# A change to a kernel

A Trainium2 kernel in raw Bass. Each change is traced through the code before it is run; then its result is given, and at the end why.

## The inputs

The reference program's inputs, by name, type and shape:

~~~text
x: float32 [32, 128, 128]
ctx_1024: float32 [32, 128, 128]
L0_xattn_Wq: float32 [128, 128]
L0_xattn_bq: float32 [128]
L0_xattn_Wk: float32 [128, 128]
L0_xattn_bk: float32 [128]
L0_xattn_Wv: float32 [128, 128]
L0_xattn_bv: float32 [128]
L0_xattn_Wo: float32 [128, 128]
L0_xattn_bo: float32 [128]
L0_ffn_conf_w: float32 [8, 128]
L0_ffn_conf_b: float32 [8]
L0_ffn_gate_w: float32 [8, 512, 128]
L0_ffn_up_w: float32 [8, 512, 128]
L0_ffn_down_w: float32 [8, 128, 512]
L0_ffn_wealth: float32 [8]
~~~

## The kernel

This version passes the check below. Parts that the changes do not touch are left out, as marked.

~~~python
from contextlib import ExitStack
import concourse.bass as bass
from concourse import mybir
ALU = mybir.AluOpType
ACT = mybir.ActivationFunctionType
# ... lines 6 to 12 stand in the diff
def attention_moe_kernel(nc, x, ctx_in, Wq, bq, Wk, bk, Wv, bv, Wo, bo,
                         conf_w, conf_b, gate_w, up_w, down_w, wealth, out):
    NB, L, D = x.shape
    E, I, _ = gate_w.shape
    H, HD = 16, D // 16
    UB = 4
    UNITS = NB // UB
    UT = UB * L
    CH = 64
    NCH = UB * L // CH
# ... lines 23 to 28 stand in the diff
            return ctx.enter_context(nc.sbuf_tensor(name, shape, dt))
        def sem(name):
            return ctx.enter_context(nc.semaphore(name))
        ident = sb("ident", [P, P])
# ... lines 33 to 36 left out
        ones = sb("ones", [P, P])
# ... lines 38 to 40 left out
        iota8 = sb("iota8", [P, E])
# ... lines 42 to 44 left out
        bq_one, bk_one = sb("bq_one", [P, 1]), sb("bk_one", [P, 1])
# ... lines 46 to 49 left out
        x_all = sb("x_all", [P, NB, P])
# ... lines 51 to 68 left out
        rZ = [sb(f"rZ{i}", [P, UT]) for i in range(2)]
        Pm = sb("Pm", [P, 4, UT])
        oT = sb("oT", [P, UT])
        stats2 = sb("stats2", [P, UB, 6])
# ... lines 73 to 82 stand in the diff
        top = sb("top", [P, UB, 8])
# ... lines 84 to 99 stand in the diff
        const_dve = sem("const_dve")
# ... lines 101 to 134 left out
        stats2_done = sem("stats2_done")
        mv2_done = sem("mv2_done")
        ve2_done = sem("ve2_done")
        rstd2_done = sem("rstd2_done")
# ... lines 139 to 146 stand in the diff
        router = sem("router")
# ... lines 148 to 170 stand in the diff
                run(i * 2 + 1, 1)
                run(i * 2 + 2, 0)
            run(UNITS - 1, (UNITS - 1) % 2)
        class Units:
            def __init__(self, engine, body):
# ... lines 176 to 181 stand in the diff
            return isinstance(u, int) and u == UNITS - 1
        @block.sync
        def _(sp):
            def load_unit(u, par):
                if not (isinstance(u, int) and u < 2):
                    sp.wait_ge(x_loaded[par], 16 * ((u - par) // 2) if isinstance(u, int) else 16 * (u // 2))
# ... lines 188 to 204 left out
            for dst, src in ((bq_c, bq), (bk_c, bk)):
                sp.dma_start(dst[:], src.unsqueeze(1)).then_inc(const_loaded, 16)
# ... lines 207 to 209 left out
            with sp.Fori(0, (UNITS - 2) // 2) as i:
# ... lines 211 to 221 stand in the diff
            def made(ins):
                ins.then_inc(const_made, 1)
                n_made[0] += 1
                pool.wait_ge(const_made, n_made[0])
# ... lines 226 to 234 left out
            ones_h = ones[:, 0:H].rearrange("p (r j) -> p r j", r=RG)
            made(pool.affine_select(headsel[:], ones_h, [[-4 * HD, RG], [-HD, 4]], ALU.is_ge, 0.0, base=0, channel_multiplier=1))
            made(pool.affine_select(headsel[:], headsel[:], [[4 * HD, RG], [HD, 4]], ALU.is_ge, 0.0, base=HD - 1, channel_multiplier=-1))
            bd = blockdiag[:].rearrange("p (h k) -> p h k", h=H)
# ... lines 239 to 245 stand in the diff
                pool.wait_ge(ve_done, u + 1)
                pool.tensor_tensor(rs[:], ve[:], minus_half[:], ALU.pow).then_inc(rs_done, 1)
            def front(u):
                rstd(mv1_done, mv1, ve1, ve1_done, rstd1, rstd1_done, u)
# ... lines 250 to 269 stand in the diff
                act.wait_ge(w_ps, 3 * u + m + 1)
                act.activation(w_hi[:, bass.ds(u * (3 * I) + m * I, I)], bank[2 + m % 2][:], ACT.Copy, scale=WSCALE).then_inc(whi_done, 1)
            def front_copies(u, par):
                act.wait_ge(xT_ps, u + 1)
                act.activation(xT[:], bank[0][:], ACT.Copy).then_inc(xT_copied, 1)
# ... lines 275 to 279 left out
            def front_exp(u, par):
                for m, (ps, ready, bneg) in enumerate(((bank[0], q_ps, bq_neg), (bank[1], k_ps, bk_neg))):
                    act.wait_ge(ready, u + 1)
                    act.activation(neg[:, m, :], ps[:], ACT.Relu, bias=bneg[:], scale=-1.0).then_inc(neg_done, 1)
                    act.wait_ge(neg_done, 2 * u + m + 1)
                    act.activation(expn[:, m, :], neg[:, m, :], ACT.Exp, scale=-1.0).then_inc(exp_done, 1)
# ... lines 286 to 326 stand in the diff
                for b in range(UB):
                    dve.bn_stats(st[:, b, :], x_all[:, bass.ds(u * UB + b, 1), :].rearrange("p o d -> p (o d)")).then_inc(st_done, 1)
            def aggregate(mv, st, mv_done):
                for b in range(UB):
                    dve.bn_aggr(mv[:, b, :], st[:, b, :]).then_inc(mv_done, 1)
# ... lines 332 to 335 left out
            def wait_x1(u):
                dve.wait_ge(x1_done, u + 1)
            def wait_stats2(u):
                dve.wait_ge(stats2_done, UB * (u + 1))
# ... lines 340 to 380 left out
            def front_state(u, par):
                dve.wait_ge(state_ps, u + 1)
                dve.tensor_tensor(state[par][:], bank[1][:].rearrange("p (b k) -> p b k", b=UB),
                                  blockdiag[:].unsqueeze(1).to_broadcast([P, UB, P]), ALU.mult).then_inc(state_done, 1)
            def mask_scores(u, t):
                dve.wait_ge(scores_ps, NBLK * u + t + 1)
                if t >= 4:
                    dve.wait_ge(av_done, NBLK * u + t - 3)
                dve.tensor_tensor(Pm[:, t % 4, :].rearrange("p (n t) -> p n t", t=CH),
                                  bank[4 + t % 2][:].rearrange("p (n t) -> p n t", t=CH),
                                  causal[:].unsqueeze(1).to_broadcast([P, UT // CH, CH]), ALU.mult).then_inc(p_done, 1)
            def tail_o(u, par):
                dve.wait_ge(av_done, NBLK * (u + 1))
                dve.wait_ge(rz_done, u + 1)
                dve.tensor_tensor(oT[:], bank[6][:], rZ[par][:], ALU.mult).then_inc(o_done, 1)
            def tail_x1(u):
                dve.wait_ge(ao_ps, u + 1)
# ... lines 398 to 421 stand in the diff
                done(dve.tensor_tensor(bids[:], conf_e[:], wealth_b[:].unsqueeze(1).to_broadcast([P, UB, E]), ALU.mult))
                dve.memset(carrier[:], 0.0)
                for b in range(UB):
                    dve.max(top[:, b, :], bids[:, b, :]).then_inc(top_done, 1)
# ... lines 426 to 501 stand in the diff
                dve.tensor_scalar(b_n[:], b_c[:], -1.0, None, ALU.mult).then_inc(const_dve, 1)
                dve.tensor_scalar(b_1[:], b_c[:], 1.0, None, ALU.add).then_inc(const_dve, 1)
            dve.tensor_reduce(headmask[:], headsel[:].rearrange("p r j -> p j r"), AX_X, ALU.add).then_inc(const_dve, 1)
            dve.wait_ge(confT_ps, 1)
            dve.tensor_copy(confT[:], bank[7][:, 0:E]).then_inc(const_dve, 1)
# ... lines 507 to 510 left out
            aggregate(mv1, stats1, mv1_done)
            front_norm(0, 0)
            front_qk(0, 0)
# ... lines 514 to 519 stand in the diff
            wait_x1(UNITS - 1)
# ... lines 521 to 542 stand in the diff
                if m == 0:
                    pe.wait_ge(w_loaded[par], 48 * (u // 2) + 48)
                    if not first(u):
# ... lines 546 to 548 left out
                for c in range(IC):
                    ins = pe.transpose(bank[2 + m % 2][:, c * P:(c + 1) * P], w_raw[par][:, m, c * P:(c + 1) * P], ident[:])
                ins.then_inc(w_ps, 1)
            def front_transposes(u, par):
# ... lines 553 to 555 left out
                for b in range(UB):
                    ins = pe.transpose(bank[0][:, b * L:(b + 1) * L], xhat[:, b, :], ident[:])
# ... lines 558 to 561 left out
                for b in range(UB):
                    ins = pe.transpose(bank[1][:, b * L:(b + 1) * L], ctx_s[par][:, b, :], ident[:])
                ins.then_inc(cT_ps, 1)
            def front_project(u, par):
# ... lines 566 to 573 left out
                for c in range(NCH):
                    ins = pe.matmul(bank[2 + c // 4][:, (c % 4) * P:(c % 4 + 1) * P], cT[:, c, :, :], Wv_s[:], start=True, stop=True)
                ins.then_inc(v_ps, 1)
            def front_ktok(u, par):
                pe.wait_ge(qk_done, 2 * u + 2)
                for b in range(UB):
                    ins = pe.transpose(bank[0][:, b * P:(b + 1) * P], kT[:, b * L:(b + 1) * L], ident[:])
                ins.then_inc(ktok_ps, 1)
            def front_state(u, par):
                pe.wait_ge(ktok_copied, u + 1)
                pe.wait_ge(vexp_done, 10 * (u + 1))
                for b in range(UB):
                    ins = pe.matmul(bank[1][:, b * P:(b + 1) * P], Ktok[:, b, :], Vtok[:, b, :], start=True, stop=True)
                ins.then_inc(state_ps, 1)
            def scores(u, par, t):
# ... lines 589 to 596 left out
                for n in range(4):
                    c = bb * 4 + n
                    for j in range(2):
                        ins = pe.matmul(bank[4 + t % 2][:, (n * 2 + j) * CH:(n * 2 + j + 1) * CH],
# ... lines 601 to 603 left out
            def values(u, par, t):
# ... lines 605 to 614 left out
                for n in range(4):
                    c = bb * 4 + n
                    for j in range(2):
                        ins = pe.matmul(bank[6][rows, c * CH:(c + 1) * CH], Vexp[par][:, c, r, j, :],
                                        Pm[:, t % 4, (n * 2 + j) * CH:(n * 2 + j + 1) * CH],
                                        start=False, stop=(j == 1), skip_group_check=True)
                ins.then_inc(av_done, 1)
# ... lines 622 to 676 stand in the diff
            front_transposes(0, 0)
# ... lines 678 to 724 stand in the diff
def kernel(**inputs):
# ... lines 726 to 740 left out
~~~

## The check

Each version is built for the chip and then run in the instruction-level simulator with its race detector on. The run must end, and the outputs must be finite and agree with the reference within bounds. A version can fail by a data race, a semaphore race, a deadlock, NaN or inf, wrong values, a read of memory that it has not written, or a refusal by the build. The simulator fills memory that was never written with NaN and refuses most reads of bytes that still belong to an earlier tile.

## Change 1, to the kernel above

~~~diff
--- before.py
+++ after.py
@@ -6,7 +6,9 @@
 AX_X = mybir.AxisListType.X
 F32 = mybir.dt.float32
 F16 = mybir.dt.float16
+BF16 = mybir.dt.bfloat16
 U32 = mybir.dt.uint32
+I32 = mybir.dt.int32
 P = 128
 WSCALE = 64.0
 EPS = 1e-5
@@ -23,6 +25,12 @@
     RG = 4
     NBLK = 2 * RG
     IC = I // P
+    TOP = 2
+    NT = NB * L
+    REGION = NT + P
+    ROW = 2 * D + 4
+    TILES = NT * TOP // P + E
+    FAR = 4.0 * NT
     assert L == P and D == P and E == UNITS and HD == 8 and L == 2 * CH
     with ExitStack() as ctx:
         def sb(name, shape, dt=F32):
@@ -73,10 +81,8 @@
         mv2 = sb("mv2", [P, UB, 2])
         ve2 = sb("ve2", [P, UB])
         rstd2 = sb("rstd2", [P, UB])
-        x2hat = sb("x2hat", [P, UB, P])
+        x2hat = [sb(f"x2hat{i}", [P, UB, P]) for i in range(2)]
         x2T = sb("x2T", [P, UT])
-        x2hi = sb("x2hi", [P, NB * L], F16)
-        x2lo = sb("x2lo", [P, NB * L], F16)
         conf = sb("conf", [P, UB, E])
         conf_e = sb("conf_e", [P, UB, E])
         bids = sb("bids", [P, UB, E])
@@ -84,16 +90,55 @@
         topi = sb("topi", [P, UB, 8], U32)
         vdiff = sb("vdiff", [P, UB])
         vexp = sb("vexp", [P, UB])
-        wts = sb("wts", [P, 2, UB])
-        hot = sb("hot", [P, 2, UB, E])
-        comb = sb("comb", [P, NB, E])
+        wts = sb("wts", [P, UB])
+        hot = sb("hot", [P, TOP, UB, E])
+        chosen = sb("chosen", [P, UB, E], BF16)
+        chosen_sum = sb("chosen_sum", [P, E])
+        before = sb("before", [P, E], BF16)
+        earlier = sb("earlier", [P, P], BF16)
+        ones_b = sb("ones_b", [P, P], BF16)
+        region = sb("region", [P, E])
+        rank = sb("rank", [P, UB, E])
+        place = sb("place", [P, TOP, UB, E])
+        rows_to = sb("rows_to", [P, TOP, UB], U32)
+        pair_id = sb("pair_id", [P, UB, TOP])
+        unit_ids = sb("unit_ids", [P, UB, TOP])
+        unit_start = sb("unit_start", [P, UB, TOP])
+        row_buf = sb("row_buf", [P, UB, TOP, ROW], F16)
+        pad_row = sb("pad_row", [P, ROW], F16)
+        ident_h = sb("ident_h", [P, P], F16)
+        tile_no = sb("tile_no", [1, TILES])
+        count = sb("count", [1, E])
+        pad_at = sb("pad_at", [1, E], I32)
+        blocks_u = sb("blocks_u", [1, E], U32)
+        blocks_s = sb("blocks_s", [1, E], U32)
+        blocks = sb("blocks", [1, E])
+        blocks_to = sb("blocks_to", [1, E])
+        passed = sb("passed", [1, TILES, E])
+        passed_blocks = sb("passed_blocks", [1, TILES, E])
+        tile_expert = sb("tile_expert", [1, TILES])
+        tile_start = sb("tile_start", [1, TILES])
+        tile_row = sb("tile_row", [1, TILES])
+        row_at = sb("row_at", [1, TILES], I32)
+        col_at = sb("col_at", [1, TILES], I32)
         w_raw = [sb(f"w_raw{i}", [P, 3, IC * P]) for i in range(2)]
         w_hi = sb("w_hi", [P, E * 3 * IC * P], F16)
         w_lo = sb("w_lo", [P, E * 3 * IC * P], F16)
+        xg = sb("xg", [P, 4, ROW], F16)
+        xgT = sb("xgT", [P, 2, 2 * P], F16)
+        y_to = sb("y_to", [P, 4], U32)
+        y_scale = sb("y_scale", [P, 4])
         silu = sb("silu", [P, 2, UT])
+        silu_warm = sb("silu_warm", [P, 1])
         hid = sb("hid", [P, 2, UT])
         hid_hi = sb("hid_hi", [P, 2, UT], F16)
         hid_lo = sb("hid_lo", [P, 2, UT], F16)
+        y_sb = sb("y_sb", [P, 4, P])
+        BACK = UNITS // 2 * UB * TOP * P
+        y_back = [w[:, 0:2 * BACK].bitcast(F32).rearrange("p (u b s d) -> p u b s d", u=UNITS // 2, b=UB, s=TOP)
+                  for w in (w_hi, w_lo)]
+        by_expert = nc.dram_tensor("by_expert", (E * REGION + P, ROW), F16, kind="Internal").ap()
+        by_token = nc.dram_tensor("by_token", (NT * TOP, D), F32, kind="Internal").ap()
         bank = [ctx.enter_context(nc.psum_tensor(f"bank{i}", [P, 512], F32)) for i in range(8)]
         const_loaded = sem("const_loaded")
         const_made = sem("const_made")
@@ -139,8 +184,10 @@
         x2hat_done = sem("x2hat_done")
         x2T_ps = sem("x2T_ps")
         x2T_copied = sem("x2T_copied")
-        x2hi_done = sem("x2hi_done")
-        x2lo_done = sem("x2lo_done")
+        row_hi_done = sem("row_hi_done")
+        row_lo_done = sem("row_lo_done")
+        row_id_done = sem("row_id_done")
+        id_next = sem("id_next")
         lg_ps = sem("lg_ps")
         lg_done = sem("lg_done")
         lg_exp = sem("lg_exp")
@@ -148,23 +195,43 @@
         top_done = sem("top_done")
         vdiff_done = sem("vdiff_done")
         vexp_act = sem("vexp_act")
+        weights_done = sem("weights_done")
+        rank_ps = sem("rank_ps")
+        placing = sem("placing")
+        before_done = sem("before_done")
+        rows_to_done = sem("rows_to_done")
+        dispatched = sem("dispatched")
+        padded = sem("padded")
+        count_ps = sem("count_ps")
+        pad_at_done = sem("pad_at_done")
+        table = sem("table")
         w_ps = sem("w_ps")
         whi_done = sem("whi_done")
         wlo_done = sem("wlo_done")
-        gu_ps = sem("gu_ps")
+        xg_loaded = [sem(f"xg_loaded{i}") for i in range(4)]
+        xgT_ps = sem("xgT_ps")
+        xgT_copied = sem("xgT_copied")
+        y_to_done = sem("y_to_done")
+        gate_ps = sem("gate_ps")
+        up_ps = sem("up_ps")
         silu_done = sem("silu_done")
         hid_done = sem("hid_done")
         hi_done = sem("hi_done")
         lo_done = sem("lo_done")
-        hid_used = sem("hid_used")
         y_ps = sem("y_ps")
-        acc_done = sem("acc_done")
+        y_done = sem("y_done")
+        y_stored = [sem(f"y_stored{i}") for i in range(4)]
+        y_loaded = [sem(f"y_loaded{i}") for i in range(UNITS)]
+        sum_done = sem("sum_done")
+        out_done = sem("out_done")
         stored = sem("stored")
         block = ctx.enter_context(nc.Block())
         x_tok = x.rearrange("b t d -> t b d")
         ctx_tok = ctx_in.rearrange("b t d -> t b d")
         out_tok = out.rearrange("b t d -> t b d")
-        N_MADE = 13
+        N_LOADS = 11
+        TABLE = 15
+        N_MADE = 24
         def steady(run):
             run(0, 0)
             with run.engine.Fori(0, (UNITS - 2) // 2) as i:
@@ -176,6 +243,18 @@
                 self.engine, self.body = engine, body
             def __call__(self, u, par):
                 self.body(u, par)
+        def tiles(engine, step, ahead=0):
+            for i in range(4):
+                step(i, i)
+            with engine.Fori(0, TILES // 4 - 2) as n:
+                for k in range(4):
+                    step(n * 4 + (4 + k), k)
+            for i in range(TILES - 4, TILES + ahead):
+                step(i, i % 4)
+        def at_least(i, n):
+            return not isinstance(i, int) or i >= n
+        def before_end(i, n=TILES):
+            return not isinstance(i, int) or i < n
         def first(u):
             return isinstance(u, int) and u == 0
         def last(u):
@@ -211,11 +290,31 @@
                 for par in range(2):
                     load_unit(i * 2 + 2 + par, par)
                     load_w(i * 2 + 2 + par, par)
-            with sp.Fori(0, UNITS) as g:
-                sp.wait_ge(acc_done, (E - 1) * UNITS * UB + UB * (g + 1))
-                sp.dma_start(out_tok[:, bass.ds(g * UB, UB), :], x_all[:, bass.ds(g * UB, UB), :]).then_inc(stored, 16)
+            sp.wait_ge(const_made, N_MADE)
+            sp.dma_start(by_expert[E * REGION:E * REGION + P, :], pad_row[:]).then_inc(padded, 16)
+            sp.wait_ge(pad_at_done, 1)
+            for e in range(E):
+                at = sp.value_load(pad_at[0:1, e:e + 1], min_val=e * REGION, max_val=e * REGION + NT)
+                sp.dma_start(by_expert[bass.ds(at, P), :], pad_row[:]).then_inc(padded, 16)
+            sp.wait_ge(padded, 16 * (E + 1))
+            sp.wait_ge(table, TABLE)
+            def load_tile(i, k):
+                at = sp.value_load(row_at[0:1, bass.ds(i, 1)], min_val=0, max_val=E * REGION)
+                if at_least(i, 4):
+                    sp.wait_ge(xgT_ps, i - 3)
+                    sp.wait_ge(y_to_done, 2 * (i - 3))
+                sp.wait_ge(dispatched, 16 * NB * TOP)
+                sp.dma_start(xg[:, k, :], by_expert[bass.ds(at, P), :]).then_inc(xg_loaded[k], 16)
+            tiles(sp, load_tile)
+            for k in range(4):
+                sp.wait_ge(y_stored[k], 16 * (TILES // 4))
+            back = by_token.rearrange("(u b t s) d -> u t b s d", u=UNITS, b=UB, s=TOP)
+            for u in range(UNITS):
+                sp.dma_start(y_back[u % 2][:, u // 2], back[u]).then_inc(y_loaded[u], 16)
+            for u in range(UNITS):
+                sp.wait_ge(out_done, u + 1)
+                sp.dma_start(out_tok[:, bass.ds(u * UB, UB), :], x_all[:, bass.ds(u * UB, UB), :]).then_inc(stored, 16)
             sp.wait_ge(stored, 16 * UNITS)
-        N_LOADS = 11
         @block.gpsimd
         def _(pool):
             n_made = [0]
@@ -239,7 +338,20 @@
             made(pool.affine_select(bd, ones[:].rearrange("p (h k) -> p h k", h=H), [[-HD, H], [0, HD]], ALU.is_ge, 0.0, base=0, channel_multiplier=1))
             made(pool.affine_select(bd, bd, [[HD, H], [0, HD]], ALU.is_ge, 0.0, base=HD - 1, channel_multiplier=-1))
             made(pool.iota(iota8[:], [[1, E]], base=0, channel_multiplier=0, allow_small_or_imprecise_dtypes=True))
+            made(pool.tensor_copy(ident_h[:], ident[:]))
+            made(pool.memset(ones_b[:], 1.0))
+            made(pool.affine_select(earlier[:], ones_b[:], [[1, P]], ALU.is_gt, 0.0, base=0, channel_multiplier=-1))
+            made(pool.iota(region[:], [[REGION, E]], base=0, channel_multiplier=0, allow_small_or_imprecise_dtypes=True))
+            made(pool.iota(pair_id[:], [[TOP * L, UB], [1, TOP]], base=0, channel_multiplier=TOP, allow_small_or_imprecise_dtypes=True))
+            made(pool.iota(tile_no[:], [[1, TILES]], base=0, channel_multiplier=0, allow_small_or_imprecise_dtypes=True))
+            made(pool.memset(before[:], 0.0))
+            made(pool.memset(unit_ids[:], float(TOP * UT)))
+            made(pool.memset(unit_start[:], 0.0))
+            pad_f = pad_row[:].bitcast(F32)
+            made(pool.memset(pad_f, 0.0))
+            made(pool.memset(pad_f[:, D + 1:D + 2], FAR))
             pool.wait_ge(const_loaded, 16 * N_LOADS)
+            pool.wait_ge(const_made, N_MADE)
             def rstd(mv_done, mv, ve, ve_done, rs, rs_done, u):
                 pool.wait_ge(mv_done, UB * (u + 1))
                 pool.tensor_tensor(ve[:], mv[:, :, 1], eps[:], ALU.add).then_inc(ve_done, 1)
@@ -250,20 +362,50 @@
                 pool.wait_ge(xhat_done, UB * (u + 1))
                 xu = x_all[:, bass.ds(u * UB, UB), :]
                 pool.tensor_tensor(xu, xu, bo_b[:].unsqueeze(1).to_broadcast([P, UB, P]), ALU.add).then_inc(xb_done, 1)
-            def tail(u):
+            row_f = row_buf[:].rearrange("p b s r -> p (b s r)").bitcast(F32).rearrange("p (b s r) -> p b s r", b=UB, s=TOP)
+            def tail(u, par):
                 rstd(mv2_done, mv2, ve2, ve2_done, rstd2, rstd2_done, u)
+                pool.wait_ge(row_hi_done, u + 1)
+                for s in range(TOP):
+                    pool.tensor_tensor(row_buf[:, :, s, D:2 * D], x2hat[par][:], row_buf[:, :, s, 0:D], ALU.subtract).then_inc(row_lo_done, 1)
+                if not first(u):
+                    pool.wait_ge(id_next, u)
+                pool.tensor_tensor(row_f[:, :, :, D + 1], pair_id[:], unit_start[:], ALU.add).then_inc(row_id_done, 1)
+            def dispatch(u):
+                pool.wait_ge(row_lo_done, TOP * (u + 1))
+                pool.wait_ge(weights_done, TOP * (u + 1))
+                pool.wait_ge(rows_to_done, u + 1)
+                pool.wait_ge(row_id_done, u + 1)
+                pool.tensor_tensor(unit_start[:], unit_start[:], unit_ids[:], ALU.add).then_inc(id_next, 1)
+                for b in range(UB):
+                    for s in range(TOP):
+                        pool.indirect_dma_start(by_expert, bass.IndirectOffsetOnAxis(ap=rows_to[:, s, b:b + 1], axis=0),
+                                                row_buf[:, b, s, :], None).then_inc(dispatched, 16)
             def body(u, par):
                 if not last(u):
                     front(u + 1)
                 if not first(u):
-                    tail(u - 1)
+                    tail(u - 1, 1 - par)
+                    dispatch(u - 1)
             front(0)
             steady(Units(pool, body))
-            tail(UNITS - 1)
-            with pool.Fori(0, E * UNITS) as n:
-                for c in range(IC):
-                    pool.wait_ge(hi_done, IC * n + c + 1)
-                    pool.tensor_tensor(hid_lo[:, c % 2, :], hid[:, c % 2, :], hid_hi[:, c % 2, :], ALU.subtract).then_inc(lo_done, 1)
+            tail(UNITS - 1, (UNITS - 1) % 2)
+            dispatch(UNITS - 1)
+            xg_f = xg[:].rearrange("p k r -> p (k r)").bitcast(F32).rearrange("p (k r) -> p k r", k=4)
+            def tile_step(i, k):
+                if at_least(i, 2):
+                    pool.wait_ge(y_done, i - 1)
+                if before_end(i):
+                    pool.wait_ge(xg_loaded[k], 16 * (i // 4) + 16)
+                    if at_least(i, 4):
+                        pool.wait_ge(y_stored[k], 16 * (i // 4))
+                    pool.tensor_tensor(y_scale[:, k:k + 1], xg_f[:, k, D:D + 1], ones[:, 0:1], ALU.mult).then_inc(y_to_done, 1)
+                    pool.tensor_copy(y_to[:, k:k + 1], xg_f[:, k, D + 1:D + 2]).then_inc(y_to_done, 1)
+                if at_least(i, 2):
+                    kk = (k - 2) % 4
+                    pool.indirect_dma_start(by_token, bass.IndirectOffsetOnAxis(ap=y_to[:, kk:kk + 1], axis=0),
+                                            y_sb[:, kk, :], None, bounds_check=NT * TOP - 1, oob_is_err=False).then_inc(y_stored[kk], 16)
+            tiles(pool, tile_step, 2)
         @block.scalar
         def _(act):
             def weights(u, m):
@@ -286,41 +428,60 @@
             def front_ktok(u, par):
                 act.wait_ge(ktok_ps, u + 1)
                 act.activation(Ktok[:].rearrange("p b d -> p (b d)"), bank[0][0:CH, :], ACT.Copy).then_inc(ktok_copied, 1)
-            def tail_x2(u):
+            def tail_x2(u, par):
                 act.wait_ge(x2T_ps, u + 1)
                 act.activation(x2T[:], bank[7][:], ACT.Copy).then_inc(x2T_copied, 1)
-                act.activation(x2hi[:, bass.ds(u * UT, UT)], bank[7][:], ACT.Copy).then_inc(x2hi_done, 1)
-            def tail_router(u):
+                if not first(u):
+                    act.wait_ge(dispatched, 16 * UB * TOP * u)
+                act.activation(row_buf[:, :, :, 0:D], x2hat[par][:].unsqueeze(2).to_broadcast([P, UB, TOP, D]), ACT.Copy).then_inc(row_hi_done, 1)
+            def tail_exp1(u):
                 act.wait_ge(lg_done, u + 1)
                 act.activation(conf_e[:], conf[:], ACT.Exp, scale=-1.0).then_inc(lg_exp, 1)
+            def tail_exp2(u):
                 act.wait_ge(vdiff_done, u + 1)
                 act.activation(vexp[:], vdiff[:], ACT.Exp).then_inc(vexp_act, 1)
             def body(u, par):
                 weights(u, 0)
                 weights(u, 1)
+                if not last(u):
+                    front_copies(u + 1, 1 - par)
                 weights(u, 2)
-                if not last(u):
-                    front_copies(u + 1, 1 - par)
+                if not first(u):
+                    tail_x2(u - 1, 1 - par)
+                if not last(u):
                     front_exp(u + 1, 1 - par)
                 if not first(u):
-                    tail_x2(u - 1)
+                    tail_exp1(u - 1)
                 if not last(u):
                     front_ktok(u + 1, 1 - par)
                 if not first(u):
-                    tail_router(u - 1)
+                    tail_exp2(u - 1)
             act.wait_ge(const_dve, 6)
             front_copies(0, 0)
             front_exp(0, 0)
             front_ktok(0, 0)
             steady(Units(act, body))
-            tail_x2(UNITS - 1)
-            tail_router(UNITS - 1)
-            with act.Fori(0, E * UNITS) as n:
-                for c in range(IC):
-                    act.wait_ge(gu_ps, IC * n + c + 1)
-                    act.activation(silu[:, c % 2, :], bank[c % 2][:], ACT.Silu, scale=1.0 / WSCALE).then_inc(silu_done, 1)
-                    act.wait_ge(hid_done, IC * n + c + 1)
-                    act.activation(hid_hi[:, c % 2, :], hid[:, c % 2, :], ACT.Copy).then_inc(hi_done, 1)
+            tail_x2(UNITS - 1, (UNITS - 1) % 2)
+            tail_exp1(UNITS - 1)
+            tail_exp2(UNITS - 1)
+            def tile_step(i, k):
+                if before_end(i):
+                    act.wait_ge(gate_ps, i + 1)
+                    if at_least(i, 2):
+                        act.wait_ge(hid_done, i - 1)
+                    act.activation(silu[:, k % 2, :], bank[k % 2][:], ACT.Silu, scale=1.0 / WSCALE).then_inc(silu_done, 1)
+                if at_least(i, 2):
+                    kk = (k - 2) % 4
+                    act.wait_ge(y_ps, i - 1)
+                    act.wait_ge(y_to_done, 2 * (i - 1))
+                    if at_least(i, 6):
+                        act.wait_ge(y_stored[kk], 16 * ((i - 2) // 4))
+                    act.activation(y_sb[:, kk, :], bank[6 + k % 2][:, 0:P], ACT.Copy, scale=y_scale[:, kk:kk + 1]).then_inc(y_done, 1)
+                if before_end(i):
+                    act.wait_ge(hid_done, i + 1)
+                    act.activation(hid_hi[:, k % 2, :], hid[:, k % 2, :], ACT.Copy).then_inc(hi_done, 1)
+            act.activation(silu_warm[:], bq_one[:], ACT.Silu)
+            tiles(act, tile_step, 2)
         @block.vector
         def _(dve):
             def stats(u, st, st_done):
@@ -398,24 +559,23 @@
                 dve.wait_ge(xb_done, u + 1)
                 xu = x_all[:, bass.ds(u * UB, UB), :]
                 dve.tensor_tensor(xu, bank[7][:].rearrange("p (b d) -> p b d", b=UB), xu, ALU.add).then_inc(x1_done, 1)
-            def tail_norm(u):
+            def tail_norm(u, par):
                 dve.wait_ge(rstd2_done, u + 1)
                 for b in range(UB):
-                    dve.tensor_scalar(x2hat[:, b, :], x_all[:, bass.ds(u * UB + b, 1), :].rearrange("p o d -> p (o d)"),
+                    dve.tensor_scalar(x2hat[par][:, b, :], x_all[:, bass.ds(u * UB + b, 1), :].rearrange("p o d -> p (o d)"),
                                       mv2[:, b, 0:1], rstd2[:, b:b + 1], ALU.subtract, ALU.mult).then_inc(x2hat_done, 1)
-            def tail_lo(u):
-                dve.wait_ge(x2hi_done, u + 1)
-                dve.tensor_tensor(x2lo[:, bass.ds(u * UT, UT)], bank[7][:], x2hi[:, bass.ds(u * UT, UT)], ALU.subtract).then_inc(x2lo_done, 1)
-            ROUTER = 15
-            def tail_router(u):
-                step = [ROUTER * u]
-                def done(ins):
-                    ins.then_inc(router, 1)
-                    step[0] = step[0] + 1
-                    dve.wait_ge(router, step[0])
+            ROUTER = 12
+            def tail_bids(u):
                 dve.wait_ge(lg_ps, u + 1)
                 lg = bank[7][:, 0:UB * E].rearrange("p (b e) -> p b e", b=UB)
                 dve.tensor_tensor(conf[:], lg, cb_b[:].unsqueeze(1).to_broadcast([P, UB, E]), ALU.add).then_inc(lg_done, 1)
+            def tail_choose(u):
+                step = [ROUTER * u]
+                def done(ins, wait=True):
+                    ins.then_inc(router, 1)
+                    step[0] = step[0] + 1
+                    if wait:
+                        dve.wait_ge(router, step[0])
                 dve.wait_ge(lg_exp, u + 1)
                 done(dve.tensor_scalar(conf[:], conf_e[:], 1.0, None, ALU.add))
                 done(dve.reciprocal(conf_e[:], conf[:]))
@@ -426,76 +586,83 @@
                 dve.wait_ge(top_done, UB * (u + 1))
                 dve.tensor_tensor(vdiff[:], top[:, :, 1], top[:, :, 0], ALU.subtract).then_inc(vdiff_done, 1)
                 for b in range(UB):
-                    ins = dve.max_index(topi[:, b, :], top[:, b, :], bids[:, b, :])
-                    if b < UB - 1:
-                        ins.then_inc(router, 1)
-                        step[0] = step[0] + 1
-                done(ins)
-                for s in range(2):
-                    ins = dve.tensor_tensor(hot[:, s], iota8[:].unsqueeze(1).to_broadcast([P, UB, E]),
-                                            topi[:, :, s:s + 1].to_broadcast([P, UB, E]), ALU.is_equal)
-                    ins.then_inc(router, 1)
-                    step[0] = step[0] + 1
+                    done(dve.max_index(topi[:, b, :], top[:, b, :], bids[:, b, :]), wait=(b == UB - 1))
+                for s in range(TOP):
+                    done(dve.tensor_tensor(hot[:, s], iota8[:].unsqueeze(1).to_broadcast([P, UB, E]),
+                                           topi[:, :, s:s + 1].to_broadcast([P, UB, E]), ALU.is_equal), wait=(s == 1))
+                done(dve.tensor_tensor(chosen[:], hot[:, 0], hot[:, 1], ALU.add))
                 dve.wait_ge(vexp_act, u + 1)
                 done(dve.tensor_scalar(vdiff[:], vexp[:], 1.0, None, ALU.add))
-                done(dve.reciprocal(wts[:, 0, :], vdiff[:]))
-                done(dve.tensor_tensor(wts[:, 1, :], wts[:, 0, :], vexp[:], ALU.mult))
-                for s in range(2):
-                    done(dve.scalar_tensor_tensor(hot[:, s], hot[:, s], 1.0 / WSCALE,
-                                                  wts[:, s, :].unsqueeze(2).to_broadcast([P, UB, E]), ALU.mult, ALU.mult))
-                dve.tensor_tensor(comb[:, bass.ds(u * UB, UB), :], hot[:, 0], hot[:, 1], ALU.add).then_inc(router, 1)
-                assert isinstance(u, int) is False or step[0] + 1 == ROUTER * (u + 1), step[0] + 1 - ROUTER * u
+                done(dve.reciprocal(wts[:], vdiff[:]))
+                if not first(u):
+                    dve.wait_ge(dispatched, 16 * UB * TOP * u)
+                dve.tensor_scalar(row_f[:, :, 0, D], wts[:], 1.0 / WSCALE, None, ALU.mult).then_inc(weights_done, 1)
+                dve.scalar_tensor_tensor(row_f[:, :, 1, D], wts[:], 1.0 / WSCALE, vexp[:], ALU.mult, ALU.mult).then_inc(weights_done, 1)
+            def tail_place(u):
+                dve.wait_ge(rank_ps, u + 1)
+                dve.tensor_tensor(rank[:], bank[7][:, 64:64 + UB * E].rearrange("p (b e) -> p b e", b=UB),
+                                  region[:].unsqueeze(1).to_broadcast([P, UB, E]), ALU.add).then_inc(placing, 1)
+                dve.tensor_reduce(chosen_sum[:], chosen[:].rearrange("p b e -> p e b"), AX_X, ALU.add).then_inc(placing, 1)
+                dve.wait_ge(placing, 3 * u + 2)
+                dve.tensor_tensor(place[:], hot[:], rank[:].unsqueeze(1).to_broadcast([P, TOP, UB, E]), ALU.mult).then_inc(placing, 1)
+                dve.tensor_tensor(before[:], before[:], chosen_sum[:], ALU.add).then_inc(before_done, 1)
+                dve.wait_ge(placing, 3 * u + 3)
+                with nc.allow_low_precision(reason="a row's number is a whole number, exact in any of the types"):
+                    dve.tensor_reduce(rows_to[:], place[:], AX_X, ALU.add).then_inc(rows_to_done, 1)
             def weights(u, m):
                 dve.wait_ge(whi_done, 3 * u + m + 1)
                 cols = bass.ds(u * (3 * I) + m * I, I)
                 dve.scalar_tensor_tensor(w_lo[:, cols], bank[2 + m % 2][:], WSCALE, w_hi[:, cols], ALU.mult, ALU.subtract).then_inc(wlo_done, 1)
+            row_f = row_buf[:].rearrange("p b s r -> p (b s r)").bitcast(F32).rearrange("p (b s r) -> p b s r", b=UB, s=TOP)
             def body(u, par):
+                if not first(u):
+                    tail_o(u - 1, 1 - par)
                 if not last(u):
                     wait_x(u + 1, 1 - par)
-                if not first(u):
-                    tail_o(u - 1, 1 - par)
-                mask_scores(u, 0)
+                mask_scores(u, 1)
                 if not last(u):
                     front_stats(u + 1, 1 - par)
+                if not first(u):
+                    tail_x1(u - 1)
                 weights(u, 0)
                 if not last(u):
                     wait_stats1(u + 1)
-                mask_scores(u, 1)
+                if not first(u):
+                    wait_x1(u - 1)
+                mask_scores(u, 2)
                 if not last(u):
                     aggregate(mv1, stats1, mv1_done)
+                if not first(u):
+                    stats(u - 1, stats2, stats2_done)
                 weights(u, 1)
                 if not last(u):
                     front_norm(u + 1, 1 - par)
-                mask_scores(u, 2)
-                if not first(u):
-                    tail_x1(u - 1)
-                    wait_x1(u - 1)
+                if not first(u):
+                    wait_stats2(u - 1)
                 mask_scores(u, 3)
                 if not first(u):
-                    stats(u - 1, stats2, stats2_done)
+                    aggregate(mv2, stats2, mv2_done)
+                mask_scores(u, 4)
+                if not first(u):
+                    tail_norm(u - 1, 1 - par)
                 weights(u, 2)
-                if not first(u):
-                    wait_stats2(u - 1)
-                mask_scores(u, 4)
-                if not first(u):
-                    aggregate(mv2, stats2, mv2_done)
+                mask_scores(u, 5)
                 if not last(u):
                     front_qk(u + 1, 1 - par)
-                if not first(u):
-                    tail_norm(u - 1)
-                mask_scores(u, 5)
+                mask_scores(u, 6)
                 if not last(u):
                     front_v(u + 1, 1 - par)
-                mask_scores(u, 6)
-                if not first(u):
-                    tail_lo(u - 1)
-                if not last(u):
+                if not first(u):
+                    tail_bids(u - 1)
+                mask_scores(u, 7)
+                if not first(u):
+                    tail_choose(u - 1)
+                if not last(u):
+                    front_state(u + 1, 1 - par)
                     front_z(u + 1, 1 - par)
-                mask_scores(u, 7)
-                if not last(u):
-                    front_state(u + 1, 1 - par)
-                if not first(u):
-                    tail_router(u - 1)
+                    mask_scores(u + 1, 0)
+                if not first(u):
+                    tail_place(u - 1)
             dve.wait_ge(const_loaded, 16 * N_LOADS)
             dve.wait_ge(const_made, N_MADE)
             for b_c, b_n, b_1 in ((bq_c, bq_neg, bq_one), (bk_c, bk_neg, bk_one)):
@@ -514,6 +681,7 @@
             front_v(0, 0)
             front_z(0, 0)
             front_state(0, 0)
+            mask_scores(0, 0)
             steady(Units(dve, body))
             tail_o(UNITS - 1, (UNITS - 1) % 2)
             tail_x1(UNITS - 1)
@@ -521,22 +689,57 @@
             stats(UNITS - 1, stats2, stats2_done)
             wait_stats2(UNITS - 1)
             aggregate(mv2, stats2, mv2_done)
-            tail_norm(UNITS - 1)
-            tail_lo(UNITS - 1)
-            tail_router(UNITS - 1)
-            with dve.Fori(0, E) as e:
-                with dve.Fori(0, UNITS) as g:
-                    n = e * UNITS + g
-                    for c in range(IC):
-                        dve.wait_ge(silu_done, IC * n + c + 1)
-                        dve.scalar_tensor_tensor(hid[:, c % 2, :], bank[2 + c % 2][:], 1.0 / WSCALE, silu[:, c % 2, :],
-                                                 ALU.mult, ALU.mult).then_inc(hid_done, 1)
-                    dve.wait_ge(y_ps, n + 1)
-                    for b in range(UB):
-                        t = g * UB + b
-                        xt = x_all[:, bass.ds(t, 1), :].rearrange("p o d -> p (o d)")
-                        w = comb[:].rearrange("p t e -> p (t e)")[:, bass.ds(t * E + e, 1)]
-                        dve.scalar_tensor_tensor(xt, bank[4][:, b * P:(b + 1) * P], w, xt, ALU.mult, ALU.add).then_inc(acc_done, 1)
+            tail_norm(UNITS - 1, (UNITS - 1) % 2)
+            tail_bids(UNITS - 1)
+            tail_choose(UNITS - 1)
+            tail_place(UNITS - 1)
+            n_table = [0]
+            def entry(ins):
+                ins.then_inc(table, 1)
+                n_table[0] += 1
+                dve.wait_ge(table, n_table[0])
+            dve.wait_ge(count_ps, 1)
+            entry(dve.tensor_copy(count[:], bank[7][0:1, 96:96 + E]))
+            dve.tensor_tensor(pad_at[:], count[:], region[0:1, :], ALU.add).then_inc(pad_at_done, 1)
+            entry(dve.tensor_scalar(blocks_u[:], count[:], float(P - 1), None, ALU.add))
+            entry(dve.tensor_scalar(blocks_s[:], blocks_u[:], P.bit_length() - 1, None, ALU.logical_shift_right))
+            entry(dve.tensor_copy(blocks[:], blocks_s[:]))
+            entry(dve.tensor_tensor_scan(blocks_to[:], ones[0:1, 0:E], blocks[:], 0.0, ALU.mult, ALU.add))
+            entry(dve.tensor_tensor(passed[:], tile_no[:].unsqueeze(2).to_broadcast([1, TILES, E]),
+                                    blocks_to[:].unsqueeze(1).to_broadcast([1, TILES, E]), ALU.is_ge))
+            entry(dve.tensor_reduce(tile_expert[:], passed[:], AX_X, ALU.add))
+            entry(dve.tensor_tensor(passed_blocks[:], passed[:], blocks[:].unsqueeze(1).to_broadcast([1, TILES, E]), ALU.mult))
+            entry(dve.tensor_reduce(tile_start[:], passed_blocks[:], AX_X, ALU.add))
+            entry(dve.tensor_tensor(tile_start[:], tile_no[:], tile_start[:], ALU.subtract))
+            entry(dve.tensor_scalar(tile_start[:], tile_start[:], float(P), None, ALU.mult))
+            entry(dve.scalar_tensor_tensor(tile_row[:], tile_expert[:], float(REGION), tile_start[:], ALU.mult, ALU.add))
+            entry(dve.tensor_scalar(row_at[:], tile_row[:], float(E * REGION), None, ALU.min))
+            entry(dve.tensor_scalar(tile_row[:], tile_expert[:], float(E - 1), None, ALU.min))
+            entry(dve.tensor_scalar(col_at[:], tile_row[:], float(3 * I), None, ALU.mult))
+            assert n_table[0] == TABLE, n_table[0]
+            def copy_T(i, k):
+                dve.wait_ge(xgT_ps, i + 1)
+                if at_least(i, 2):
+                    dve.wait_ge(up_ps, i - 1)
+                dve.tensor_copy(xgT[:, k % 2, :], bank[4 + k % 2][:, 0:P].bitcast(F16)).then_inc(xgT_copied, 1)
+            def tile_step(i, k):
+                dve.wait_ge(silu_done, i + 1)
+                dve.wait_ge(up_ps, i + 1)
+                dve.scalar_tensor_tensor(hid[:, k % 2, :], bank[2 + k % 2][:], 1.0 / WSCALE, silu[:, k % 2, :],
+                                         ALU.mult, ALU.mult).then_inc(hid_done, 1)
+                if before_end(i, TILES - 2):
+                    copy_T(i + 2, k + 2)
+                dve.wait_ge(hi_done, i + 1)
+                dve.tensor_tensor(hid_lo[:, k % 2, :], hid[:, k % 2, :], hid_hi[:, k % 2, :], ALU.subtract).then_inc(lo_done, 1)
+            copy_T(0, 0)
+            copy_T(1, 1)
+            tiles(dve, tile_step)
+            for u in range(UNITS):
+                dve.wait_ge(y_loaded[u], 16)
+                xu = x_all[:, u * UB:(u + 1) * UB, :]
+                dve.tensor_tensor(xu, xu, y_back[u % 2][:, u // 2, :, 0, :], ALU.add).then_inc(sum_done, 1)
+                dve.wait_ge(sum_done, u + 1)
+                dve.tensor_tensor(xu, xu, y_back[u % 2][:, u // 2, :, 1, :], ALU.add).then_inc(out_done, 1)
         @block.tensor
         def _(pe):
             def weights(u, par, m):
@@ -622,55 +825,67 @@
             def tail_out(u):
                 pe.wait_ge(o_done, u + 1)
                 if not first(u):
-                    pe.wait_ge(lg_done, u)
+                    pe.wait_ge(rows_to_done, u)
                 for b in range(UB):
                     ins = pe.matmul(bank[7][:, b * P:(b + 1) * P], oT[:, b * L:(b + 1) * L], Wo_s[:], start=True, stop=True)
                 ins.then_inc(ao_ps, 1)
-            def tail_x2(u):
+            def tail_x2(u, par):
                 pe.wait_ge(x2hat_done, UB * (u + 1))
                 for b in range(UB):
-                    ins = pe.transpose(bank[7][:, b * L:(b + 1) * L], x2hat[:, b, :], ident[:])
+                    ins = pe.transpose(bank[7][:, b * L:(b + 1) * L], x2hat[par][:, b, :], ident[:])
                 ins.then_inc(x2T_ps, 1)
             def tail_logits(u):
                 pe.wait_ge(x2T_copied, u + 1)
-                pe.wait_ge(x2lo_done, u + 1)
                 for b in range(UB):
                     ins = pe.matmul(bank[7][:, b * E:(b + 1) * E], x2T[:, b * L:(b + 1) * L], confT[:], start=True, stop=True)
                 ins.then_inc(lg_ps, 1)
+            def tail_rank(u):
+                pe.wait_ge(router, 12 * u + 10)
+                if not first(u):
+                    pe.wait_ge(before_done, u)
+                ps = bank[7][:, 64:64 + UB * E]
+                pe.matmul(ps, earlier[:], chosen[:].rearrange("p b e -> p (b e)"), start=True, stop=False, skip_group_check=True)
+                for b in range(UB - 1):
+                    pe.matmul(ps[:, (b + 1) * E:].rearrange("p (n e) -> p n e", e=E), ones_b[:],
+                              chosen[:, b:b + 1, :].to_broadcast([P, UB - 1 - b, E]), start=False, stop=False, skip_group_check=True)
+                pe.matmul(ps.rearrange("p (b e) -> p b e", b=UB), ones_b[:], before[:].unsqueeze(1).to_broadcast([P, UB, E]),
+                          start=False, stop=True, skip_group_check=True).then_inc(rank_ps, 1)
             def body(u, par):
-                scores(u, par, 0)
+                if not first(u):
+                    tail_out(u - 1)
                 weights(u, par, 0)
-                scores(u, par, 1)
-                if not first(u):
-                    tail_out(u - 1)
-                weights(u, par, 1)
                 values(u, par, 0)
                 scores(u, par, 2)
+                weights(u, par, 1)
                 values(u, par, 1)
                 scores(u, par, 3)
                 if not last(u):
                     front_transposes(u + 1, 1 - par)
-                weights(u, par, 2)
                 values(u, par, 2)
                 scores(u, par, 4)
-                if not last(u):
-                    front_project(u + 1, 1 - par)
+                weights(u, par, 2)
                 values(u, par, 3)
                 scores(u, par, 5)
+                if not first(u):
+                    tail_x2(u - 1, 1 - par)
+                if not last(u):
+                    front_project(u + 1, 1 - par)
                 values(u, par, 4)
                 scores(u, par, 6)
                 if not first(u):
-                    tail_x2(u - 1)
-                if not last(u):
-                    front_ktok(u + 1, 1 - par)
+                    tail_logits(u - 1)
                 values(u, par, 5)
                 scores(u, par, 7)
+                if not last(u):
+                    front_ktok(u + 1, 1 - par)
                 values(u, par, 6)
+                values(u, par, 7)
                 if not last(u):
                     front_state(u + 1, 1 - par)
-                if not first(u):
-                    tail_logits(u - 1)
-                values(u, par, 7)
+                    scores(u + 1, 1 - par, 0)
+                    scores(u + 1, 1 - par, 1)
+                if not first(u):
+                    tail_rank(u - 1)
             pe.wait_ge(const_made, N_MADE)
             pe.wait_ge(const_loaded, 16 * N_LOADS)
             pe.transpose(bank[7][:, 0:E], conf_s[:], ident[0:E, 0:E]).then_inc(confT_ps, 1)
@@ -678,47 +893,62 @@
             front_project(0, 0)
             front_ktok(0, 0)
             front_state(0, 0)
+            scores(0, 0, 0)
+            scores(0, 0, 1)
             steady(Units(pe, body))
             tail_out(UNITS - 1)
-            tail_x2(UNITS - 1)
+            tail_x2(UNITS - 1, (UNITS - 1) % 2)
             tail_logits(UNITS - 1)
+            tail_rank(UNITS - 1)
+            pe.wait_ge(before_done, UNITS)
+            pe.matmul(bank[7][:, 96:96 + E], ones_b[:], before[:], start=True, stop=True).then_inc(count_ps, 1)
+            def transposes(i, k):
+                pe.wait_ge(xg_loaded[k % 4], 16 * (i // 4) + 16)
+                if at_least(i, 2):
+                    pe.wait_ge(xgT_copied, i - 1)
+                for half in range(2):
+                    ins = pe.transpose(bank[4 + k % 2][:, half * (P // 2):(half + 1) * (P // 2)].bitcast(F16),
+                                       xg[:, k % 4, half * P:(half + 1) * P], ident_h[:])
+                ins.then_inc(xgT_ps, 1)
+            def gate_up(i, k):
+                col = pe.value_load(col_at[0:1, bass.ds(i, 1)], min_val=0, max_val=(E - 1) * 3 * I)
+                pe.wait_ge(xgT_copied, i + 1)
+                if at_least(i, 2):
+                    pe.wait_ge(hid_done, i - 1)
+                x_hi, x_lo = xgT[:, k % 2, 0:P], xgT[:, k % 2, P:2 * P]
+                for m, ready in ((0, gate_ps), (1, up_ps)):
+                    for c in range(IC):
+                        ps = bank[2 * m + k % 2][:, c * P:(c + 1) * P]
+                        w = bass.ds(col + (m * I + c * P), P)
+                        pe.matmul(ps, w_hi[:, w], x_hi, start=(c == 0), stop=False, skip_group_check=True)
+                        pe.matmul(ps, w_hi[:, w], x_lo, start=False, stop=False, skip_group_check=True)
+                        ins = pe.matmul(ps, w_lo[:, w], x_hi, start=False, stop=True, skip_group_check=True)
+                    ins.then_inc(ready, 1)
+            def down(i, k):
+                col = pe.value_load(col_at[0:1, bass.ds(i, 1)], min_val=0, max_val=(E - 1) * 3 * I)
+                pe.wait_ge(lo_done, i + 1)
+                if at_least(i, 2):
+                    pe.wait_ge(y_done, i - 1)
+                ps = bank[6 + k % 2][:, 0:P]
+                for c in range(IC):
+                    h = slice(c * P, (c + 1) * P)
+                    w = bass.ds(col + (2 * I + c * P), P)
+                    pe.matmul(ps, hid_hi[:, k % 2, h], w_hi[:, w], start=(c == 0), stop=False)
+                    pe.matmul(ps, hid_hi[:, k % 2, h], w_lo[:, w], start=False, stop=False)
+                    ins = pe.matmul(ps, hid_lo[:, k % 2, h], w_hi[:, w], start=False, stop=(c == IC - 1))
+                ins.then_inc(y_ps, 1)
+            def tile_step(i, k):
+                if before_end(i):
+                    gate_up(i, k)
+                if before_end(i, TILES - 2):
+                    transposes(i + 2, k + 2)
+                if at_least(i, 2):
+                    down(i - 2, (k - 2) % 4)
             pe.wait_ge(wlo_done, 3 * E)
-            pe.wait_ge(router, 15 * UNITS)
-            with pe.Fori(0, E) as e:
-                with pe.Fori(0, UNITS) as g:
-                    n = e * UNITS + g
-                    def gate_up(c):
-                        if c >= 2:
-                            pe.wait_ge(hid_done, IC * n + c - 1)
-                        for m in range(2):
-                            ps = bank[2 * m + c % 2]
-                            col = e * (3 * I) + (m * I + c * P)
-                            tok = bass.ds(g * UT, UT)
-                            pe.matmul(ps[:], w_hi[:, bass.ds(col, P)], x2hi[:, tok], start=True, stop=False)
-                            pe.matmul(ps[:], w_hi[:, bass.ds(col, P)], x2lo[:, tok], start=False, stop=False)
-                            ins = pe.matmul(ps[:], w_lo[:, bass.ds(col, P)], x2hi[:, tok], start=False, stop=True)
-                        ins.then_inc(gu_ps, 1)
-                    def down(c):
-                        pe.wait_ge(lo_done, IC * n + c + 1)
-                        col = e * (3 * I) + (2 * I + c * P)
-                        for b in range(UB):
-                            ps = bank[4][:, b * P:(b + 1) * P]
-                            tok = slice(b * P, (b + 1) * P)
-                            pe.matmul(ps, hid_hi[:, c % 2, tok], w_hi[:, bass.ds(col, P)], start=(c == 0 and b == 0), stop=False, skip_group_check=True)
-                            pe.matmul(ps, hid_hi[:, c % 2, tok], w_lo[:, bass.ds(col, P)], start=False, stop=False, skip_group_check=True)
-                            ins = pe.matmul(ps, hid_lo[:, c % 2, tok], w_hi[:, bass.ds(col, P)], start=False, stop=(c == IC - 1), skip_group_check=True)
-                        if c == IC - 1:
-                            ins.then_inc(y_ps, 1)
-                        else:
-                            ins.then_inc(hid_used, 1)
-                    gate_up(0)
-                    gate_up(1)
-                    down(0)
-                    gate_up(2)
-                    down(1)
-                    gate_up(3)
-                    down(2)
-                    down(3)
+            pe.wait_ge(table, TABLE)
+            transposes(0, 0)
+            transposes(1, 1)
+            tiles(pe, tile_step, 2)
 _INS = ['x', 'ctx_1024', 'L0_xattn_Wq', 'L0_xattn_bq', 'L0_xattn_Wk', 'L0_xattn_bk', 'L0_xattn_Wv', 'L0_xattn_bv',
         'L0_xattn_Wo', 'L0_xattn_bo', 'L0_ffn_conf_w', 'L0_ffn_conf_b', 'L0_ffn_gate_w', 'L0_ffn_up_w',
         'L0_ffn_down_w', 'L0_ffn_wealth']
~~~

### Trace

1. Hunks in order.
- Constants: TOP=2, REGION=NT+P, ROW=2D+4, TILES; dtypes BF16 and I32.
- Buffers: `x2hat` doubled; `x2hi`, `x2lo`, `comb` removed; routing tables, `row_buf`, `xg`, `xgT`, `y_sb` added; `y_back` aliases `w_hi`/`w_lo`; DRAM `by_expert`, `by_token`.
- Semaphores: row, rank, placing, dispatch, table and tile semaphores; N_MADE 13 to 24.
- `tiles` helper.
- SP: pad rows, tile loads, read-back, output.
- Pool: constants, row building, scatters, tile scatter.
- ACT: `row_hi`, split exps, tile silu and scaling.
- DVE: reordered body, placement, table, tile step, final sums.
- PE: reordered body, `tail_rank`, tile matmuls (banks 0-7).

2. Sizes. IC=4 follows from the old `gate_up(3)`. With E=8 (the name `iota8` suggests it): UNITS=8, NB=32, NT=4096, REGION=4224, TILES=72, ROW=260. Removing `x2hi` and `x2lo` frees 16 KiB per partition. The additions (`row_buf` 4160 B, `xg` 2080, two `passed` tables of 2304, `x2hat` and `y_sb` 2048 each, `xgT` 1024) come to about that, so growth is small. `y_back` needs 8192 F16 columns of 12288.

3. Counts. The new `made` calls are `ident_h`, `ones_b`, `earlier`, `region`, `pair_id`, `tile_no`, `before`, `unit_ids`, `unit_start` and two on `pad_f`: 11, and 13+11=24. Router: add 1, reciprocal 2, `bids` 3, four `max_index` 7, two `hot` 9, `chosen` 10, `vdiff` 11, `wts` 12 = ROUTER. PE waits `12 * u + 10`, which is `chosen`. Table entries: 15 = TABLE, with `pad_at` outside.

4. Does DVE overwrite a `Pm` slot too early? `mask_scores(u + 1, 0)` now runs before `tail_o(u)`, and `if t >= 4` gives it no `av_done` wait. Slot 0 was last read by `values(u, 4)`. The mask waits `scores_ps` of `scores(u + 1, 0)`, which PE issues after `values(u, 7)`. The Trainium skill's TensorE page states that matmuls start and complete in program order, so that increment follows the read. Slots 1 to 3 are written after `tail_o`. Closed.

5. Can the reordered body deadlock? Middle trip u.
- PE `tail_out(u-1)` needs `o_done`, from DVE's first call, whose `av_done` was met in the previous body.
- `values(u,1)` needs mask 1, second on DVE.
- `front_transposes(u+1)` needs `front_norm`. Before that DVE needs `ao_ps`, scores 2 and weights 0 and 1, all earlier on PE, and Pool's `front(u+1)`, first on Pool.
- PE `tail_x2(u-1)` needs `tail_norm`, behind mask 4; scores 4 is earlier on PE. ACT reaches `row_hi` after weights 2, also earlier.
- `tail_bids` needs logits, issued after scores 6; masks up to 6 precede it.
- `tail_choose` needs `vexp_act`, behind ACT `front_ktok`; PE issues that after scores 7, whose needs are met.
- `front_state` and scores 0 of u+1 follow values 7; mask 7 is done.
- `tail_rank` follows `chosen`, and `tail_place` is last.
No cycle appears. The waits inside `scores`, `values`, `front_z` and `front_project` are left out.

6. Bank 7. Logits use columns 0:32, ranks 64:96, counts 96:104. `tail_rank` waits for `chosen`, which follows the DVE logits read. `tail_out(u)` waits `rows_to_done` u, after the rank read. The count matmul waits `before_done` UNITS, after the last rank read. The first rank matmul starts over all 32 columns and later ones add on written columns. Closed.

7. Rank arithmetic. `earlier[p,j]` is 1 for j>p, so out[m] sums p<m. Batches b add to b+1 onward; `before` adds earlier units. `before` in BF16 reaches at most 32 per partition and expert, which is exact. Its next-unit read follows `rank_ps`, for which PE waited `before_done`. F32 row numbers up to 33792 are exact.

8. Row building. F32 index 128 is F16 256:258 (weight) and 129 is 258:260 (id), so hi, lo, weight and id fill all 260 columns. ACT's overwrite waits `16 * UB * TOP * u`; Pool's `row_lo` and `row_id` follow `row_hi_done`; DVE's weights and the later `rows_to` write follow the same dispatched wait. Dispatch waits for all four parts. In the loop's first trip u-1 is the expression i*2, so `first` is false and the waits ask for 0. No increment of a later unit can meet them, since that unit's scatter needs those writes. `x2hat[par]` is rewritten two units later, after `rstd2_done`, which Pool posts after its read.

9. Are any `by_expert` rows read unwritten? Expert e has rows up to its count, then 128 pad rows at `pad_at`, within REGION. A tile reaches at most 127 rows past the count. Surplus tiles clamp to E*REGION, which is padded. SP waits `padded` 16*9, TABLE and all 1024 dispatch increments before reading. Pad and scatter rows are disjoint. Closed.

10. Table chain. ceil(count/128) by shift 7, scan, `tile_no >= blocks_to` summed gives the expert; start, row and column follow, with a wait after each. Sum of blocks is at most 72, so every real tile is covered. `tile_row` is reused only after `row_at` completes.

11. Tile loop slots. `tiles` covers 0-3, 4-67 and 68-71, plus 72 and 73 where ahead=2. Load i waits `xgT_ps` i-3 and `y_to_done` 2(i-3): tile i-4 is fully read. `xgT` slots wait `up_ps` i-1. Gate/up banks wait `hid_done` i-1, which implies silu read. `hid_hi` i follows `y_ps` i-1, so down(i-2) has read; `hid_lo` follows `hi_done`. At i=4 ACT's `y_stored` wait is 16*(2//4)=0; at i=6 it is 16. Each `y_stored[k]` reaches 16*18.

12. Tile-loop cycle? `hid_hi` i needs down(i-2), which follows transposes(i+2), needing load i+2, hence `y_to_done` 2(i-1), posted in Pool step i-2 after `y_done` i-3. All are earlier steps. At i=73 Pool stores tile 71. Closed.

13. PSUM groups in `gate_up`. `start=(c == 0)` is set once per bank. The Trainium skill's PSUM page says it clears the whole bank's bits, and a later write without it overwrites where the bit is clear; columns per c are disjoint, so c=1..3 begin cleanly. Transposes write F16 from F16 in unit-step even runs.

14. Read-back. `y_to` is (token*2+s); pads carry 16384, above 8191, and are skipped. SP waits all four `y_stored`, so PE has finished reading `w_hi`/`w_lo` before `y_back` overwrites them. Each unit has its own `y_loaded`, and `sum_done` separates the two additions.

15. Pool touches only SBUF in all its new instructions. The riskiest new access is the early mask in step 4, closed by PE completion order under `scores_ps`; next is `y_back` over the weights, closed by `sp.wait_ge(y_stored[k], 16 * (TILES // 4))`. Residual risk lies in left-out waits and in the builder's handling of runtime registers. The forecast is a pass.

Verdict before the run: it passes the check (chance of passing: 75 in 100).

### Result

The version produced NaN or inf.

~~~text
NonfiniteError: row_buf has 7 nan elements, 0.021033653846153848%
~~~

## Trying a fix

The message counts 7 NaN elements in `row_buf`. At 0.021033653846153848% that is 7 of 33280, or 128 partitions times 260: one F16 row `row_buf[:, b, s, :]` as the scatter reads it. Columns 256 to 259 are two F32 words, weight and id. The low half of an arbitrary F32 weight has an all-ones F16 exponent and a nonzero mantissa in 2046 of 65536 patterns, about 4 of 128. So the weights are finite, and the F16 type of `row_buf[:, b, s, :]` in `indirect_dma_start` makes them NaN. The repair moves the same bytes as F32. A finite F16 upper half never holds F32's all-ones exponent, so hi and lo pairs stay finite. `by_expert`, the pad stores and the `xg` load have the same slip.

~~~diff
--- before.py
+++ after.py
@@ -138,5 +138,5 @@
         y_back = [w[:, 0:2 * BACK].bitcast(F32).rearrange("p (u b s d) -> p u b s d", u=UNITS // 2, b=UB, s=TOP)
                   for w in (w_hi, w_lo)]
-        by_expert = nc.dram_tensor("by_expert", (E * REGION + P, ROW), F16, kind="Internal").ap()
+        by_expert = nc.dram_tensor("by_expert", (E * REGION + P, ROW // 2), F32, kind="Internal").ap()
         by_token = nc.dram_tensor("by_token", (NT * TOP, D), F32, kind="Internal").ap()
         bank = [ctx.enter_context(nc.psum_tensor(f"bank{i}", [P, 512], F32)) for i in range(8)]
@@ -292,11 +292,12 @@
                     load_w(i * 2 + 2 + par, par)
             sp.wait_ge(const_made, N_MADE)
-            sp.dma_start(by_expert[E * REGION:E * REGION + P, :], pad_row[:]).then_inc(padded, 16)
+            sp.dma_start(by_expert[E * REGION:E * REGION + P, :], pad_row[:].bitcast(F32)).then_inc(padded, 16)
             sp.wait_ge(pad_at_done, 1)
             for e in range(E):
                 at = sp.value_load(pad_at[0:1, e:e + 1], min_val=e * REGION, max_val=e * REGION + NT)
-                sp.dma_start(by_expert[bass.ds(at, P), :], pad_row[:]).then_inc(padded, 16)
+                sp.dma_start(by_expert[bass.ds(at, P), :], pad_row[:].bitcast(F32)).then_inc(padded, 16)
             sp.wait_ge(padded, 16 * (E + 1))
             sp.wait_ge(table, TABLE)
+            xg_f = xg[:].rearrange("p k r -> p (k r)").bitcast(F32).rearrange("p (k r) -> p k r", k=4)
             def load_tile(i, k):
                 at = sp.value_load(row_at[0:1, bass.ds(i, 1)], min_val=0, max_val=E * REGION)
@@ -305,5 +306,5 @@
                     sp.wait_ge(y_to_done, 2 * (i - 3))
                 sp.wait_ge(dispatched, 16 * NB * TOP)
-                sp.dma_start(xg[:, k, :], by_expert[bass.ds(at, P), :]).then_inc(xg_loaded[k], 16)
+                sp.dma_start(xg_f[:, k, :], by_expert[bass.ds(at, P), :]).then_inc(xg_loaded[k], 16)
             tiles(sp, load_tile)
             for k in range(4):
@@ -381,5 +382,5 @@
                     for s in range(TOP):
                         pool.indirect_dma_start(by_expert, bass.IndirectOffsetOnAxis(ap=rows_to[:, s, b:b + 1], axis=0),
-                                                row_buf[:, b, s, :], None).then_inc(dispatched, 16)
+                                                row_f[:, b, s, :], None).then_inc(dispatched, 16)
             def body(u, par):
                 if not last(u):
~~~

Every transfer of a row now reads 130 F32 words, all finite: 128 words of F16 pairs, the weight and the id. Row pitch stays 520 bytes, both sides share one type, and no count or wait changes. PE reads only columns 0 to 255 as F16, so no weight half meets an F16 read again. New risk lies in the bitcast views as DMA operands. The larger risk is a later fault in the tile loop or the read-back, which the first stop may have hidden. Chance of passing: 77 in 100.

The patched version passed the check.

The run confirms that moving rows as F32 satisfies the check; the patched version was not run on a chip. The patch only quiets the check, since the same 520 bytes move at the same points. It gives up no overlap and no part of the change. "The pad stores" lack the slip: their words are 0 and 16384, never NaN as F16; F32 there only matches `by_expert`. No run tested the `xg` load alone.

## Why change 1 failed

The rule that decides is that the simulator tests an operand in the type it is accessed as, so mixed bytes need a type in which every word is finite. It fits the message's count of 7, and the patch, which changes only the named types, bears it out. Before the change F16 parts and F32 weights lay in separate tensors, `x2hi`, `x2lo` and `comb`. On a chip F16 to F16 is no cast, and the Trainium skill's DMA page calls the default op memcpy, so only the checker objects.

The trace in hindsight. Step 8 went wrong. It noted "F32 index 128 is F16 256:258 (weight) and 129 is 258:260 (id)" and closed on coverage and ordering. It assumed that a byte-correct mixed row is harmless whatever type the DMA names. The NaN check was stated; the low-half bit patterns were not worked out.

Steps 9 and 14 followed rows through `by_expert` and `xg` for written bytes and ids only; both were F16 too and would carry the same patterns. The patched version names F32 in the scatter, in `by_expert` and in the load of `xg`.

Step 5 calls mask 1 "second on DVE"; in the middle trip `tail_o` and `wait_x` precede it, so it is the third call, without effect on the finding. Step 15 says that Pool touches only SBUF in its new instructions, yet its scatters write `by_expert` and `by_token` in DRAM; what holds is that they touch no PSUM. It also left residual risk only in left-out waits and runtime registers, and the failure lay in neither.

To carry over. When a change packs F32 fields into an F16 buffer, check the bit patterns of each half in the type that every DMA or instruction names. Moving finite F16 pairs as F32 is safe; moving F32 words as F16 passes a NaN check only where neither half of any word is NaN or inf as F16, as in the pad rows.
